# A change to a kernel

A Trainium2 kernel in raw Bass. Each change is traced through the code before it is run; then its result is given, and at the end why.

## The inputs

From the reference program:

~~~python
kernel_name = 'mk_recurrent_d2_jaxref_r8_15bdc5'
~~~

The reference program's inputs, by name, type and shape:

~~~text
L0_attn_x: float32 [2, 1024, 256]
L0_attn_time_maa_x: float32 [1, 1, 256]
L0_attn_time_maa_w: float32 [1, 1, 256]
L0_attn_time_maa_k: float32 [1, 1, 256]
L0_attn_time_maa_v: float32 [1, 1, 256]
L0_attn_time_maa_r: float32 [1, 1, 256]
L0_attn_time_maa_g: float32 [1, 1, 256]
L0_attn_time_maa_w1: float32 [256, 160]
L0_attn_time_maa_w2: float32 [5, 32, 256]
L0_attn_time_decay: float32 [1, 1, 256]
L0_attn_time_decay_w1: float32 [256, 64]
L0_attn_time_decay_w2: float32 [64, 256]
L0_attn_time_faaaa: float32 [4, 64]
L0_attn_W_r: float32 [256, 256]
L0_attn_W_k: float32 [256, 256]
L0_attn_W_v: float32 [256, 256]
L0_attn_W_g: float32 [256, 256]
L0_attn_W_o: float32 [256, 256]
L0_attn_ln_gamma: float32 [256]
L0_attn_ln_beta: float32 [256]
L0_ffn_w_gate: float32 [256, 1024]
L0_ffn_w_up: float32 [256, 1024]
L0_ffn_w_down: float32 [1024, 256]
L1_attn_w_in: float32 [1024, 256]
L1_attn_w_param: float32 [1032, 256]
L1_attn_w_out: float32 [256, 512]
L1_ffn_w_gate: float32 [1024, 256]
L1_ffn_w_up: float32 [1024, 256]
L1_ffn_w_down: float32 [256, 1024]
~~~

## The kernel

This version passes the check below. Parts that the changes do not touch are left out, as marked.

~~~python
from contextlib import ExitStack
import concourse.bass as bass
from concourse import mybir
F32 = mybir.dt.float32
BF16 = mybir.dt.bfloat16
I8 = mybir.dt.int8
ALU = mybir.AluOpType
ACT = mybir.ActivationFunctionType
AX = mybir.AxisListType
P = 128
TOKENS, BATCH, C = 2048, 2, 256
T = 256
NT = TOKENS // T
NQ = T // P
CH = C // P
HEADS, HD = 4, 64
DMIX, NMIX, DDEC = 32, 5, 64
HID = 1024
SH, SD = 8, 64
SEQ_T = 128
SCH = SEQ_T * SH // P
# ... lines 22 to 26 left out
LEVELS = [1, 2, 4, 8, 16, 32, 64]
BLOCKS = {s: sum(CH * T // z for z in (1, 2, 4, 8, 16, 32, 64) if z < s) for s in (1, 2, 4, 8, 16, 32, 64, 128)}
VEC = {n: i for i, n in enumerate(["maa_x", "maa_w", "maa_k", "maa_v", "maa_r", "maa_g", "decay", "bonus", "gamma", "beta"])}
# ... lines 30 to 61 stand in the diff
        return Tile(self.reg, self.off + 1)
def build_block(nc, A):
    with ExitStack() as ctx:
        def sb(name, shape, dt=F32):
            return ctx.enter_context(nc.sbuf_tensor(name, shape, dt))
        def sem(name):
            return ctx.enter_context(nc.semaphore(name))
        W = {n: sb("sb_" + n, list(A[n].shape)) for n in A
             if n not in ("x", "out", "cs_dram", "x_dram", "w_mix2b", "w_dec2")}
        W["w_mix2b"], W["w_dec2"] = sb("sb_mix2b", [NQ * DMIX, C]), sb("sb_dec2", [NQ * DDEC, C])
        vec = W["vecs"]
        ident = sb("ident", [P, P])
        masks = sb("masks", [P, len(LEVELS) - 1, NQ * HEADS * 32], I8)
        same = sb("same", [P, NQ * HEADS * 64], I8)
        before = sb("before", [P, P])
        head_reset = sb("head_reset", [P, NQ * SH])
        keep = sb("keep", [P, NT + 1])
        half_neg = sb("half_neg", [P, 8])
        X = sb("X", [P, NQ, C])
        xn = sb("xn", [P, NQ, C])
# ... lines 82 to 88 left out
        kT = sb("kT", [P, CH, T])
        rT = sb("rT", [P, CH, T])
        v = sb("v", [P, NQ, C])
        gT = sb("gT", [P, CH, T])
        rU = sb("rU", [P, CH, T])
# ... lines 94 to 100 stand in the diff
        meanvar = sb("meanvar", [P, NQ * 2])
        var_eps = sb("var_eps", [P, NQ])
        rstd = sb("rstd", [P, NQ])
        head_var = sb("head_var", [P, NQ * HEADS])
        head_rstd = sb("head_rstd", [P, NQ * HEADS])
        gsum = sb("gsum", [P, NQ * HEADS])
        th = [sb(f"th{i}", [P, 512]) for i in range(2)]
        thF = sb("thF", [P, NQ * C])
        hid = sb("hid", [P, 8, T])
# ... lines 110 to 115 left out
        BC = sb("BC", [P, 2, SEQ_T, SH])
# ... lines 117 to 120 left out
        cs16 = sb("cs16", [NQ * SCH, P])
        cs_col = sb("cs_col", [P, NQ * SCH])
# ... lines 123 to 134 left out
        psum = ctx.enter_context(nc.psum_tensor("psum", [P, BANKS, 512], F32))
# ... lines 136 to 148 stand in the diff
        pool_step = sem("pool_step")
        act_step = sem("act_step")
        dve_step = sem("dve_step")
        passed = sem("passed")
# ... lines 153 to 159 left out
        lev_ready = sem("lev_ready")
        lev_done = sem("lev_done")
        lev_taken = sem("lev_taken")
        sums_ready = sem("sums_ready")
        dec_ready = sem("dec_ready")
        k0_ready = sem("k0_ready")
        q0_ready = sem("q0_ready")
        th_ready = sem("th_ready")
# ... lines 168 to 170 left out
        sparse_ready = sem("sparse_ready")
# ... lines 172 to 199 left out
            def __init__(self, eng, s):
                self.eng, self.s, self.n = eng, s, 0
            def did(self, ins):
                self.n += 1
                ins.then_inc(self.s, 1)
                return self.n
            def after(self, n=None):
                if self.n:
                    self.eng.wait_ge(self.s, self.n if n is None else n)
# ... lines 209 to 212 left out
        def wait_filled(eng, t, name):
            b, n = t.place(name)
            eng.wait_ge(filled[b], n)
        def wait_freed(eng, t, name):
            b, n = t.place(name)
            eng.wait_ge(freed[b], n + 1)
        def free(ins, t, name):
            ins.then_inc(freed[t.place(name)[0]], 1)
        def flat(t):
            return t[:, :, :].rearrange("p a b -> p (a b)")
        def block_decay(s):
# ... lines 224 to 230 stand in the diff
        @block.sync
        def _(sp_):
            def load(names, group):
                for n in names:
                    sp_.dma_start(W[n][:, :], A[n]).then_inc(loads[group], 16)
            def load_twice(n, group):
# ... lines 237 to 242 stand in the diff
                sp_.wait_ge(s, value)
                sp_.sem_inc(passed, 1)
            def one(a, b, last=False):
                if a:
                    wait(xn_ready, a.count(1, 1))
                    sp_.dma_start(X[:, :, :], tokens("x", a.at() * T if last else a.next().at() * T)).then_inc(x_loaded, 16)
# ... lines 249 to 252 left out
                if b:
# ... lines 254 to 272 left out
                    sp_.dma_start(tokens("out", b.at() * T), thFB[:, :].rearrange("p (q c) -> p q c", q=NQ)).then_inc(
                        out_stored, 16)
            for s in (X_rows, X_stored, cs_stored, cs_loaded, out_stored):
                sp_.sem_inc(s, 16)
            for s in (x1_saved, out_ready):
# ... lines 278 to 292 stand in the diff
            one(None, Tile(None, NT - 1, last=True))
            sp_.wait_ge(out_stored, 16 * (NT + 1))
# ... lines 295 to 297 left out
            def did(ins):
                steps.did(ins)
                steps.after()
# ... lines 301 to 355 left out
        def _(act):
            steps = Steps(act, act_step)
            a_ = nc.scalar
            def ffn_tanh(t, name, buf, ready, made=None):
                wait_filled(act, t, name + "g")
                if made:
                    wait_freed(act, t, made + "u")
                a_.activation(buf[:, :], ps(t, name + "g")[:, :], ACT.Tanh, scale=0.5).then_inc(ready, 1)
# ... lines 364 to 385 left out
            def xnT_copy(t):
                wait_filled(act, t, "xT")
                free(a_.activation(xnT[:, :, 1:T + 1], ps(t, "xT")[:, :].rearrange("p (h t) -> p h t", h=CH),
                                   ACT.Identity), t, "xT")
            def one(a, b):
# ... lines 391 to 413 left out
                def softplus():
# ... lines 415 to 419 left out
                    a_.activation(sp[2][:, :], sp[1][:, :], ACT.Ln, bias=1.0).then_inc(soft_ready, 1)
                def decay_tanh():
                    wait_filled(act, a, "dw")
                    free(a_.activation(decT[:, :], ps(a, "dw")[:, 0:P], ACT.Tanh), a, "dw")
                def decay_exp():
# ... lines 425 to 431 stand in the diff
                                           bias=vec[:, d0 + 1:d0 + 2]), a, f"w{q}")
                def block_decays():
                    act.wait_ge(sums_ready, a.count(1, 1))
                    a_.activation(dec[:, :], dec[:, :], ACT.Exp, scale=-1.0).then_inc(dec_ready, 1)
                def receptances():
# ... lines 437 to 443 left out
                def gate_tanh():
                    wait_filled(act, a, "g")
                    a_.activation(flat(gT), ps(a, "g")[:, :], ACT.Tanh, scale=0.5).then_inc(g_tanh, 1)
# ... lines 447 to 466 left out
                    a_.activation(thF[:, :], ps(a, "F0")[:, :], ACT.Tanh, scale=0.25).then_inc(thF_ready, 1)
# ... lines 468 to 471 left out
                        ins = a_.activation(ynT[:, h, :], ps(a, "yT")[:, h * T:(h + 1) * T], ACT.Identity,
                                            scale=vec[:, g0:g0 + 1], bias=vec[:, b0:b0 + 1])
# ... lines 474 to 480 left out
                    a_.activation(thFB[:, :], ps(b, "F1")[:, :], ACT.Tanh, scale=0.25).then_inc(thFB_ready, 1)
                if a and b:
# ... lines 483 to 522 left out
                    ffn_tanh(b, "n2", thB[0], thB_ready, "n0")
                    ffn_tanh(b, "n3", thB[1], thB_ready, "n1")
# ... lines 525 to 552 stand in the diff
                    x1_kept()
# ... lines 554 to 570 left out
                    ffn_tanh(b, "n2", thB[0], thB_ready, "n0")
# ... lines 572 to 580 stand in the diff
            steps = Steps(dve, dve_step)
            did, after = steps.did, steps.after
# ... lines 583 to 616 left out
            def vcol(name, h):
                return vec[:, 2 * VEC[name] + h:2 * VEC[name] + h + 1]
# ... lines 619 to 626 left out
            def hidden_p(t, n):
                hidden(t, f"p{n}", n, th[n % 2], th_ready, hid)
# ... lines 629 to 639 left out
            def mix_g_scaled(t):
# ... lines 641 to 647 stand in the diff
                    half = slice(q * P, (q + 1) * P)
# ... lines 649 to 651 left out
            def mix_add(t, f):
# ... lines 653 to 672 left out
            def level_update(t, s):
                two = block_decay(s).rearrange("p (b two) -> p b two", two=2)
                kk, qq = halves(flat(kT), s), halves(flat(rT), s)
                n = CH * T // (2 * s)
# ... lines 677 to 699 stand in the diff
                k_ins, q_ins = level_update(t, 64)
                k_ins.then_inc(k0_ready, 1)
                q_ins.then_inc(q0_ready, 1)
            def sparse_compare(t, m, i):
                if i == 0:
                    dve.wait_ge(abs_ready, t.count(4, 2 * m + 2))
                first, count = (0, 3, 5)[i], 3 - i
# ... lines 707 to 713 left out
            def sparse_sums():
                did(d.tensor_tensor(wins[:, 0:2, :], b3[:, :, 0, :], b3[:, :, 1, :], ALU.add))
                did(d.tensor_tensor(wins[:, 2:4, :], beats[:, 1:3, :], beats[:, 3:5, :], ALU.add))
            def sparse_rest():
                after()
                outer = wins[:, 0:4:3, :]
                did(d.tensor_tensor(outer, outer, b3[:, :, 2, :], ALU.add))
                did(d.tensor_tensor(wins[:, 1:3, :], wins[:, 1:3, :], beats[:, 0:6:5, :], ALU.subtract))
            def sparse_count():
                sparse_sums()
                sparse_rest()
# ... lines 725 to 743 left out
            def one(a, b):
                def state_kept():
                    did(d.tensor_scalar(S[:, 0:1, :, :].rearrange("p z a b -> p (z a b)"),
                                        S[:, NQ:NQ + 1, :, :].rearrange("p z a b -> p (z a b)"),
                                        keep[:, bass.ds(a.at(), 1)], None, ALU.mult))
                def compare(m):
                    for i in range(3):
                        sparse_compare(a, m, i)
                def next_stats():
                    dve.wait_ge(x_loaded, a.count(16, 32))
                    norm_stats(X)
                def next_normed():
                    norm_apply(X, xn, a.count(3, 2), xn_ready)
                    d.tensor_scalar(xnT[:, :, 0:1], xnT[:, :, T:T + 1], keep[:, bass.ds(a.next().at(), 1)], None,
                                    ALU.mult).then_inc(carry_ready, 1)
                def gate_0():
                    dve.wait_ge(g_tanh, a.count(1, 1))
                    free(d.scalar_tensor_tensor(out=flat(gT), in0=flat(gT), scalar=1.0, in1=ps(a, "g")[:, :],
# ... lines 762 to 786 stand in the diff
                    did(d.tensor_scalar(gsum[:, :], gsum[:, :], 1.0 / HD, None, ALU.mult))
# ... lines 788 to 801 left out
                    free(d.scalar_tensor_tensor(out=thF[:, :], in0=thF[:, :], scalar=1.0, in1=ps(a, "F0")[:, :],
                                                op0=ALU.add, op1=ALU.mult), a, "F0")
                def out_gated():
                    wait_freed(dve, a, "yT")
                    d.tensor_tensor(flat(ygT), flat(ynT), flat(gT), ALU.mult).then_inc(yg_ready, 1)
# ... lines 807 to 809 left out
                    free(d.tensor_tensor(thF[:, :], thF[:, :], ps(a, "s0")[:, :], ALU.mult), a, "s0")
# ... lines 811 to 834 left out
                def res_gate(n):
                    dve.wait_ge(res_tanh, b.count(2, n + 1))
                    gv = gate[:, 2 * n:2 * n + 2, :].rearrange("p a b -> p (a b)")
# ... lines 838 to 846 stand in the diff
                    dve.wait_ge(to_end_ready, b.count(1, 1))
                    for s in range(NQ):
                        wait_filled(dve, b, f"bt{s}")
# ... lines 850 to 862 left out
                    did(d.tensor_copy(S1[:, 1, :], ps(b, "st")[:, 0:SD]))
# ... lines 864 to 866 left out
                                                     in1=ps(b, "st")[:, c * SD:(c + 1) * SD], op0=ALU.mult, op1=ALU.add)
# ... lines 868 to 876 left out
                def result():
                    dve.wait_ge(thFB_ready, b.count(1, 1))
                    free(d.scalar_tensor_tensor(out=thFB[:, :], in0=thFB[:, :], scalar=1.0, in1=ps(b, "F1")[:, :],
                                                op0=ALU.add, op1=ALU.mult), b, "F1")
                    wait_freed(dve, b, "F1")
                    wait_filled(dve, b, "s1")
                    free(d.tensor_tensor(thFB[:, :], thFB[:, :], ps(b, "s1")[:, :], ALU.mult), b, "s1")
# ... lines 884 to 915 stand in the diff
# ... lines 916 to 922 left out
# ... lines 923 to 934 stand in the diff
# ... lines 935 to 951 left out
# ... lines 952 to 985 stand in the diff
# ... lines 986 to 993 left out
# ... lines 994 to 1000 stand in the diff
            t_ = nc.tensor
            def open_bank(t, name):
                b, n = t.place(name)
                pe.wait_ge(freed[b], n)
            def close_bank(ins, t, name):
                ins.then_inc(filled[t.place(name)[0]], 1)
            def project(t, name, parts, first_row=0):
# ... lines 1008 to 1023 left out
            def project_p(t, n, suffix):
                hidden_pair(t, f"p{n}{suffix}", {"g": "f_gate", "u": "f_up"}[suffix], n, lambda h: xnT[:, h, 1:T + 1])
# ... lines 1026 to 1030 left out
                hidden_pair(t, f"n{n}u", "n_up", n, halves_of(xn1T))
# ... lines 1032 to 1037 stand in the diff
            def transposes(t, name, src):
# ... lines 1039 to 1064 left out
            def proj(t, f):
# ... lines 1066 to 1092 stand in the diff
                ins = [None] * 2
# ... lines 1094 to 1098 left out
                for e in range(2):
                    close_bank(ins[e], t, f"L{e}")
# ... lines 1101 to 1121 stand in the diff
            def tokens_first(w, width, q, col):
                return (col, P, [xn1T[:, h, q * P:(q + 1) * P] for h in range(CH)],
                        [W[w][:, h * width:(h + 1) * width] for h in range(CH)])
            def ssd_proj(t, name, w, half):
                weights_first(t, name, packed(w, SH * SD), CH, [2 * half * P, (2 * half + 1) * P], halves_of(xn1T))
# ... lines 1127 to 1163 left out
            def loaded(first, group, count):
                if first:
                    pe.wait_ge(loads[group], 16 * count)
            def one(a, b):
# ... lines 1168 to 1174 left out
                def rank_mix():
# ... lines 1176 to 1184 left out
                    for h in range(CH):
                        for q in range(NQ):
                            ins = t_.matmul(ps(a, "a")[q * DMIX:(q + 1) * DMIX, T:T + P], w1(h, P, DMIX),
                                            xxxT[:, h, q * P:(q + 1) * P], start=(h == 0), stop=(h == CH - 1),
                                            skip_group_check=True)
# ... lines 1190 to 1192 left out
                def steps_turned():
                    open_bank(b, "dt")
                    pe.sem_inc(passed, 1)
# ... lines 1196 to 1202 stand in the diff
                    mix_four(a)
# ... lines 1204 to 1209 left out
                            ins = t_.matmul(ps(a, "dw")[q * DDEC:(q + 1) * DDEC, 0:P],
                                            W["w_dec1"][:, h * DDEC:(h + 1) * DDEC], mixed["w"][:, h, q * P:(q + 1) * P],
                                            start=(h == 0), stop=(h == CH - 1), skip_group_check=True)
# ... lines 1213 to 1231 left out
                def receptances():
                    pe.wait_ge(mix_ready, a.count(5, 3))
                    proj(a, "r")
# ... lines 1235 to 1239 left out
                def gate_in():
                    pe.wait_ge(mix_ready, a.count(5, 5))
                    proj(a, "g")
# ... lines 1243 to 1248 stand in the diff
                    open_bank(a, "k0T")
                    for q in range(NQ):
                        for h in range(CH):
                            ins = t_.transpose(ps(a, "k0T")[:, q * C + h * P:q * C + (h + 1) * P],
                                               kT[:, h, q * P:(q + 1) * P], ident[:, :])
                    close_bank(ins, a, "k0T")
                def chunk_states():
# ... lines 1256 to 1263 stand in the diff
                    wait_freed(pe, a, "L1")
# ... lines 1265 to 1271 stand in the diff
                    pe.wait_ge(yn_ready, a.count(1, 1))
# ... lines 1273 to 1278 left out
                def next_turned():
                    pe.wait_ge(xn_ready, a.count(1, 2))
                    transposes(a.next(), "xT", xn)
# ... lines 1282 to 1286 left out
                def X1():
                    project(b, "X1", [tokens_first("w_X", SH * SD, 1, 0)])
                def carries():
                    pe.wait_ge(prefix_ready, b.count(1, 1))
                    project(b, "csum", [(0, P, [before[:, :]],
# ... lines 1292 to 1305 stand in the diff
                            ins = t_.transpose(ps(b, f"bt{s}")[:, c * SD:(c + 1) * SD], Bf[r, c * P:(c + 1) * P],
# ... lines 1307 to 1309 left out
                def scores(part):
                    wait_freed(pe, b, "C1")
                    ssd_scores(b, part)
# ... lines 1313 to 1319 left out
                            ins = t_.matmul(ps(b, "st")[64 * s:64 * s + 64, c * SD:(c + 1) * SD], Brow[:, s, c, :],
                                            Xrow[:, s, c, :], start=True, stop=True)
# ... lines 1322 to 1338 left out
                if a and b:
# ... lines 1340 to 1344 left out
                    steps_turned()
# ... lines 1346 to 1381 stand in the diff
                    outputs()
# ... lines 1383 to 1391 left out
                    next_turned()
# ... lines 1393 to 1428 stand in the diff
                    open_bank(b, "dtT")
# ... lines 1430 to 1454 left out
            for f in freed:
# ... lines 1456 to 1462 stand in the diff
    k, n = w.shape[0] // P, w.shape[1]
    return np.ascontiguousarray(w.reshape(k, P, n).transpose(1, 0, 2).reshape(P, k * n))
def _layout(np, v):
    pre = "L0_attn_"
    vecs = np.stack([v[pre + n].reshape(C) for n in
# ... lines 1468 to 1479 left out
    out["f_gate"] = _tiles(np, units(v["L0_ffn_w_gate"]))
    out["f_up"] = _tiles(np, units(v["L0_ffn_w_up"]))
# ... lines 1482 to 1485 left out
    out["w_res"] = _tiles(np, w_in[inner:].T)
    par = v["L1_attn_w_param"].reshape(SH, 1 + 2 * SD, C)
    out["w_dt"] = _tiles(np, np.pad(par[:, 0].T, ((0, 0), (0, DMIX - SH))))
    out["w_B"] = _tiles(np, par[:, 1:1 + SD].reshape(inner, C).T)
    out["w_C"] = _tiles(np, par[:, 1 + SD:].reshape(inner, C).T)
# ... lines 1491 to 1509 left out
~~~

## The check

Each version is built for the chip and then run in the instruction-level simulator with its race detector on. The run must end, and the outputs must be finite and agree with the reference within bounds. A version can fail by a data race, a semaphore race, a deadlock, NaN or inf, wrong values, a read of memory that it has not written, or a refusal by the build. The simulator fills memory that was never written with NaN and refuses most reads of bytes that still belong to an earlier tile. The race detector takes semaphore waits and drains, with what follows from them, as order. Queue order serves between TensorE's matmuls and transposes, except in the row-tile case below; on another engine it does not order a compute instruction's write after an earlier compute instruction's read, whatever the distance. It also counts as data races, when nothing orders them, two engines on one PSUM bank and 32-partition quadrant, reads included; two matmuls from different row tiles of one tiling mode into one bank and quadrant; and two Pool instructions in which different Q7 cores both read or both write the same 16 partitions, the cores being counted from each operand's start partition. A wait on an engine's compute instruction covers its earlier compute instructions. Most reads of SBUF or PSUM bytes last written under another tensor's name are refused, padding included.

## Change 1, to the kernel above

~~~diff
--- before.py
+++ after.py
@@ -30,32 +30,41 @@
 FEAT = {"w": 0, "k": 1, "v": 2, "r": 3, "g": 4}
 FILLS = [["xT", "mix_w", "dw", "w0", "k", "mix_g0", "L0", "k0T", "p3g", "F0"],
          ["p0g", "mix_k", "w1", "p1g", "mix_g1", "L1", "kv", "p3u", "yT"],
-         ["p0u", "mix_r", "p1u", "r", "g", "p2g", "Y0", "s0"],
-         ["a", "mix_v", "v", "p2u", "Y1"],
+         ["p0u", "mix_r", "p1u", "r", "D0", "g", "p2g", "Y0", "s0"],
+         ["a", "mix_v", "v", "D1", "p2u", "Y1"],
          ["xT1", "csum", "C1", "bt0", "sc1", "ys1", "n1u", "n3u"],
          ["dt", "B0", "res0", "bt1", "sc3", "n0g", "n2g", "s1"],
          ["X0", "B1", "res1", "sc0", "st", "n0u", "n2u", "F1"],
-         ["X1", "C0", "csT", "sc2", "ys0", "n1g", "n3g"]]
+         ["X1", "C0", "sc2", "ys0", "n1g", "n3g"]]
 BANKS = len(FILLS)
 RING = BANKS // 2
 BANK = {n: b for b, names in enumerate(FILLS) for n in names}
 NTH = {n: i + 1 for names in FILLS for i, n in enumerate(names)}
 PER = [len(names) for names in FILLS]
 LAST_FILLS = ["xT1", "dtT", "X0", "X1", "dt", "csum", "B0", "B1", "C0", "C1", "n0g", "n0u", "n1g", "n1u", "res0", "res1",
-              "csT", "bt0", "bt1", "sc0", "sc2", "sc1", "sc3", "n2g", "n2u", "st", "n3g", "n3u", "ys0", "ys1", "F1",
+              "bt0", "bt1", "sc0", "sc2", "sc1", "sc3", "n2g", "n2u", "st", "n3g", "n3u", "ys0", "ys1", "F1",
               "s1"]
-FILLED_BEFORE = [NT * PER[b] + (b == BANK["xT"]) if b < RING else (NT - 1) * PER[b] for b in range(BANKS)]
+FIRST_FILLS = [["xT", "mix_w", "dw", "k", "L0", "k0T"],
+               ["mix_k", "L1", "kv", "yT"],
+               ["mix_r", "r", "D0", "Y0", "s0"],
+               ["a", "mix_v", "v", "D1", "Y1"],
+               ["p0g", "w0", "p2g", "g"], ["p0u", "w1", "p2u", "F0"], ["p1g", "mix_g0", "p3g"], ["p1u", "mix_g1", "p3u"]]
+FIRST = {n: (b, i + 1) for b, names in enumerate(FIRST_FILLS) for i, n in enumerate(names)}
+EXTRA = [len(names) - (PER[b] if b < RING else 0) for b, names in enumerate(FIRST_FILLS)]
+FILLED_BEFORE = [EXTRA[b] + (NT * PER[b] + (b == BANK["xT"]) if b < RING else (NT - 1) * PER[b]) for b in range(BANKS)]
 class Tile:
-    def __init__(self, reg, off=0, last=False):
-        self.reg, self.off, self.last = reg, off, last
+    def __init__(self, reg, off=0, first=False, last=False):
+        self.reg, self.off, self.first, self.last = reg, off, first, last
     def count(self, per, n):
         return n + per * self.off if self.reg is None else self.reg * per + (n + per * self.off)
     def place(self, name):
         if self.last:
             i = LAST_FILLS.index(name)
             return i % BANKS, FILLED_BEFORE[i % BANKS] + i // BANKS + 1
+        if self.first:
+            return FIRST[name]
         b = BANK[name]
-        return b, self.count(PER[b], NTH[name])
+        return b, self.count(PER[b], NTH[name] + EXTRA[b])
     def at(self):
         return self.off if self.reg is None else self.reg + self.off
     def next(self):
@@ -94,7 +103,7 @@
         dec = sb("dec", [P, BLOCKS[128] + CH * NQ])
         own = sb("own", [P, 2, CH * NQ, 64])
         other = sb("other", [64, 2, CH * NQ, 64])
-        S = sb("S", [P, NQ + 1, CH, P])
+        S = sb("S", [P, NQ + 1, CH, HD])
         x1 = sb("x1", [P, NQ, C])
         x1_prev = sb("x1_prev", [P, NQ, C])
         stats = sb("stats", [P, NQ * 6])
@@ -136,13 +145,16 @@
         def ps(t, name):
             return psum[:, t.place(name)[0], :]
         lev_pair = psum[:, BANK["L0"]:BANK["L0"] + 2, :]
-        def by_half(name):
-            return psum[:, BANK[name + "0"]:BANK[name + "0"] + NQ, :]
+        own_pair = psum[:, BANK["D0"]:BANK["D0"] + 2, :]
+        def by_half(t, name):
+            first = t.place(name + "0")[0]
+            return psum[:, first:first + NQ, :]
         def steps_of(t):
             return ps(t, "dt")[:, 0:64].rearrange("p (q x) -> p q x", q=NQ)[:, :, 0:SH]
+        sums_at = slice((SCH - 1) * SD, (SCH - 1) * SD + NQ * SCH)
         filled = [sem(f"filled{b}") for b in range(BANKS)]
         freed = [sem(f"freed{b}") for b in range(BANKS)]
-        loads = {g: sem("loads_" + g) for g in ("vecs", "ffn0", "mix", "proj", "down0", "ssd", "ffn1")}
+        loads = {g: sem("loads_" + g) for g in ("vecs", "ffn0", "ffn0_rest", "mix", "proj", "down0", "ssd", "ffn1")}
         x_loaded = sem("x_loaded")
         const_ready = sem("const_ready")
         masks_ready = sem("masks_ready")
@@ -224,7 +236,7 @@
             return dec[:, BLOCKS[s]:BLOCKS[s] + CH * T // s]
         cs_dram, x_dram = A["cs_dram"], A["x_dram"]
         def rounds(eng, one):
-            one(Tile(None, 0), None)
+            one(Tile(None, 0, first=True), None)
             with eng.Fori(1, NT) as it:
                 one(Tile(it), Tile(it, -1))
             one(None, Tile(None, NT - 1, last=True))
@@ -237,6 +249,10 @@
                 rows = A[n].shape[0]
                 for q in range(NQ):
                     sp_.dma_start(W[n][q * rows:(q + 1) * rows, :], A[n]).then_inc(loads[group], 16)
+            def ffn_units(first, end, group):
+                for n in ("f_gate", "f_up"):
+                    sp_.dma_start(W[n].rearrange("p (h c) -> p h c", h=CH)[:, :, first:end],
+                                  A[n].rearrange("p (h c) -> p h c", h=CH)[:, :, first:end]).then_inc(loads[group], 16)
             def tokens(name, first):
                 return A[name][bass.ds(first, T), :].rearrange("(q p) c -> p q c", p=P)
             def wait(s, value):
@@ -278,15 +294,16 @@
                 sp_.sem_inc(s, 1)
             sp_.dma_start(X[:, :, :], tokens("x", 0)).then_inc(x_loaded, 16)
             load(["vecs"], "vecs")
-            load(["f_gate", "f_up"], "ffn0")
+            ffn_units(0, 2 * P, "ffn0")
             load(["w_mix1", "w_mix2a"], "mix")
             load_twice("w_mix2b", "mix")
             load(["w_dec1", "w_rkvgo"], "proj")
             load_twice("w_dec2", "proj")
+            ffn_units(2 * P, HID, "ffn0_rest")
             load(["f_down"], "down0")
+            one(Tile(None, 0, first=True), None)
             load(["w_dt", "w_X", "w_B", "w_C", "w_res", "w_sout"], "ssd")
             load(["n_gate", "n_up", "n_down"], "ffn1")
-            one(Tile(None, 0), None)
             with sp_.Fori(1, NT - 1) as it:
                 one(Tile(it), Tile(it, -1))
             one(Tile(None, NT - 1), Tile(None, NT - 2), last=True)
@@ -425,7 +442,7 @@
                     wait_filled(act, a, "w0")
                     wait_filled(act, a, "w1")
                     d0 = 2 * VEC["decay"]
-                    a_.activation(dec[:, 0:T].rearrange("p (q t) -> p q t", q=NQ), by_half("w")[:, :, 0:P], ACT.Exp,
+                    a_.activation(dec[:, 0:T].rearrange("p (q t) -> p q t", q=NQ), by_half(a, "w")[:, :, 0:P], ACT.Exp,
                                   bias=vec[:, d0:d0 + 1])
                     for q in range(NQ):
                         free(a_.activation(dec[:, T + q * P:T + (q + 1) * P], ps(a, f"w{q}")[:, P:2 * P], ACT.Exp,
@@ -525,28 +542,28 @@
                     next_copied()
                     ffn_tanh_1()
                 elif a:
+                    rank_tanh()
                     ffn_tanh(a, "p0", th[0], th_ready)
-                    rank_tanh()
+                    decay_tanh()
+                    ffn_tanh(a, "p1", th[1], th_ready)
                     ffn_abs(a, 0)
-                    decay_tanh()
                     decay_exp()
-                    ffn_tanh(a, "p1", th[1], th_ready)
+                    ffn_abs(a, 1)
                     copy(a, kT[:, :, :], "k", CH)
+                    receptances()
                     block_decays()
                     copy(a, v[:, :, :], "v", NQ)
-                    ffn_abs(a, 1)
-                    receptances()
-                    gate_tanh()
                     ffn_tanh(a, "p2", th[0], th_ready, "p0")
+                    ffn_tanh(a, "p3", th[1], th_ready, "p1")
+                    ffn_abs(a, 2)
                     others()
                     copy(a, k0n[:, :, :], "k0T", NQ)
-                    ffn_abs(a, 2)
-                    ffn_tanh(a, "p3", th[1], th_ready, "p1")
                     ffn_abs(a, 3)
+                    gate_tanh()
                     copy(a, y[:, :, :], "Y0", NQ)
                     squares()
+                    out_scaled()
                     ffn_tanh_0()
-                    out_scaled()
                     next_copied()
                 else:
                     copy(b, xn1T[:, :, :], "xT1", CH)
@@ -572,9 +589,10 @@
                     ffn_tanh(b, "n3", thB[1], thB_ready, "n1")
                     ffn_tanh_1()
                 steps.restart()
+            act.wait_ge(const_ready, 2)
+            a_.activation(head_var[:, :], half_neg[:, :], ACT.Identity)
             act.wait_ge(loads["vecs"], 16)
-            act.wait_ge(const_ready, 2)
-            xnT_copy(Tile(None, 0))
+            xnT_copy(Tile(None, 0, first=True))
             rounds(act, one)
         @block.vector
         def _(dve):
@@ -641,7 +659,7 @@
                 wait_filled(dve, t, "mix_g0")
                 wait_filled(dve, t, "mix_g1")
                 did(d.scalar_tensor_tensor(out=mixed["g"][:, 0, :].rearrange("p (q t) -> p q t", q=NQ),
-                                           in0=by_half("mix_g")[:, :, 0:P], scalar=vcol("maa_g", 0),
+                                           in0=by_half(t, "mix_g")[:, :, 0:P], scalar=vcol("maa_g", 0),
                                            in1=dxT[:, 0, :].rearrange("p (q t) -> p q t", q=NQ),
                                            op0=ALU.add, op1=ALU.mult))
                 for q in range(NQ):
@@ -677,23 +695,29 @@
                 k_ins = d.tensor_tensor(kk[:, :, 0, :], kk[:, :, 0, :], two[:, :, 1:2].to_broadcast([P, n, s]), ALU.mult)
                 q_ins = d.tensor_tensor(qq[:, :, 1, :], qq[:, :, 1, :], two[:, :, 0:1].to_broadcast([P, n, s]), ALU.mult)
                 return k_ins, q_ins
-            def level_take(n, first_col):
+            def level_take(n):
                 s = LEVELS[n]
                 out = halves(own[:, :, :, :].rearrange("p e g x -> p (e g x)"), s)[:, :, 1, :].rearrange(
                     "p (e b) s -> p e b s", e=2)
-                data = lev_pair[:, :, first_col:first_col + CH * NQ * 32].rearrange("p e (b s) -> p e b s", s=s)
+                data = lev_pair[:, :, 0:CH * NQ * 32].rearrange("p e (b s) -> p e b s", s=s)
                 return d.copy_predicated(out, masks[:, n, :].rearrange("p (e b s) -> p e b s", e=2, s=s), data)
             def level_step(t, n):
                 dve.wait_ge(lev_done, t.count(6, n + 1))
-                if n == 0:
-                    dve.sem_inc(passed, 1)
-                    taken = did(d.copy_predicated(own[:, :, :, :].rearrange("p e g x -> p e (g x)"),
-                                                  same[:, :].rearrange("p (e x) -> p e x", e=2), lev_pair[:, :, 0:256]))
                 for ins in level_update(t, LEVELS[n]):
                     did(ins)
-                if n == 0:
-                    after(taken)
-                level_take(n, 256 if n == 0 else 0).then_inc(lev_ready, 1)
+                if n == 1:
+                    for e in range(2):
+                        wait_freed(dve, t, f"D{e}")
+                        dve.sem_inc(passed, 1)
+                level_take(n).then_inc(lev_ready, 1)
+            def own_keys(t):
+                dve.wait_ge(lev_ready, t.count(6, 1))
+                dve.sem_inc(passed, 1)
+                for e in range(2):
+                    wait_filled(dve, t, f"D{e}")
+                    dve.sem_inc(passed, 1)
+                    free(d.copy_predicated(own[:, e, :, :].rearrange("p g x -> p (g x)"), same[:, 256 * e:256 * e + 256],
+                                           own_pair[:, e, 0:256]), t, f"D{e}")
             def last_update(t):
                 wait_filled(dve, t, "L0")
                 wait_filled(dve, t, "L1")
@@ -762,25 +786,26 @@
                                                 op0=ALU.add, op1=ALU.mult), a, "g")
                 def states_0():
                     wait_filled(dve, a, "kv")
-                    kv = ps(a, "kv")[:, :].rearrange("p (q h c) -> p q h c", q=NQ, h=CH)
+                    kv = ps(a, "kv")[:, 0:NQ * CH * HD].rearrange("p (q h c) -> p q h c", q=NQ, h=CH)
                     for q in range(NQ):
                         if q:
                             after()
                         for h in range(CH):
                             whole = BLOCKS[128] + h * NQ + q
-                            for par in range(2):
-                                r, cols = slice(64 * par, 64 * par + 64), slice(64 * par, 64 * par + 64)
-                                ins = d.scalar_tensor_tensor(out=S[r, q + 1, h, cols], in0=S[r, q, h, cols],
-                                                             scalar=dec[r, whole:whole + 1], in1=kv[r, q, h, cols],
-                                                             op0=ALU.mult, op1=ALU.add)
-                                if (q, h, par) != (NQ - 1, CH - 1, 1):
-                                    did(ins)
+                            ins = d.scalar_tensor_tensor(out=S[:, q + 1, h, :], in0=S[:, q, h, :],
+                                                         scalar=dec[:, whole:whole + 1], in1=kv[:, q, h, :],
+                                                         op0=ALU.mult, op1=ALU.add)
+                            if (q, h) != (NQ - 1, CH - 1):
+                                did(ins)
                     free(ins, a, "kv")
                 y3, yc3, ysq3 = (flat(t).rearrange("p (n d) -> p n d", d=HD) for t in (y, yc, ysq))
                 def centred():
                     wait_freed(dve, a, "Y0")
                     wait_filled(dve, a, "Y1")
-                    free(d.tensor_tensor(flat(y), flat(y), ps(a, "Y1"), ALU.add), a, "Y1")
+                    y5, Y5 = (t.rearrange("p (m e d) -> p m e d", e=2, d=HD) for t in (flat(y), ps(a, "Y1")))
+                    did(d.tensor_tensor(y5[0:64, :, 1, :], y5[0:64, :, 1, :], Y5[0:64, :, 1, :], ALU.add))
+                    free(d.tensor_tensor(y5[64:P], y5[64:P], Y5[64:P], ALU.add), a, "Y1")
+                    after()
                     wait_freed(dve, a, "Y1")
                     did(d.tensor_reduce(gsum[:, :], y3, AX.X, ALU.add))
                     after()
@@ -838,9 +863,9 @@
                     free(d.scalar_tensor_tensor(out=gv, in0=gv, scalar=1.0, in1=ps(b, f"res{n}")[:, :],
                                                 op0=ALU.add, op1=ALU.mult), b, f"res{n}")
                 def end_args():
-                    wait_filled(dve, b, "csT")
-                    free(d.tensor_scalar(cs_col[:, :], ps(b, "csT")[:, 0:NQ * SCH], -1.0, None, ALU.mult), b, "csT")
-                    wait_freed(dve, b, "csT")
+                    wait_filled(dve, b, "bt0")
+                    did(d.tensor_scalar(cs_col[:, :], ps(b, "bt0")[:, sums_at], -1.0, None, ALU.mult))
+                    after()
                     dve.wait_ge(cs_masked, b.count(1, 1))
                     d.tensor_tensor(to_end[:, :], cs_row[:, :, P - 1], cs_col[:, :], ALU.add).then_inc(end_arg, 1)
                 def B_decayed():
@@ -884,32 +909,27 @@
                     wait_freed(dve, b, "s1")
                     d.scalar_tensor_tensor(out=thFB[:, :], in0=thFB[:, :], scalar=0.125, in1=flat(x1_prev),
                                            op0=ALU.mult, op1=ALU.add).then_inc(out_ready, 1)
-                if a:
+                if a and b:
                     state_kept()
                     hidden_p(a, 0)
                     mix_scaled(a, "w")
                     mix_add(a, "w")
                     mix_scaled(a, "k")
-                if b:
                     prefixes()
-                if a:
                     mix_scaled(a, "r")
                     mix_add(a, "k")
                     mix_scaled(a, "v")
                     mix_add(a, "r")
                     mix_add(a, "v")
-                if b:
                     sums()
-                if a:
                     decay_sums(a)
                     hidden_p(a, 1)
                     mix_g_scaled(a)
                     mix_add(a, "g")
-                    dve.wait_ge(masks_ready, 1)
+                    next_stats()
                     dve.wait_ge(dec_ready, a.count(1, 1))
-                if a and b:
                     level_step(a, 0)
-                    next_stats()
+                    own_keys(a)
                     level_step(a, 1)
                     sparse_compare(a, 0, 0)
                     level_step(a, 2)
@@ -923,12 +943,12 @@
                     gate_0()
                     last_update(a)
                     res_gate(0)
-                    sparse_select(0)
                     res_gate(1)
                     end_args()
                     hidden_p(a, 2)
                     states_0()
                     B_decayed()
+                    sparse_select(0)
                     decayed_scores(0)
                     hidden_p(a, 3)
                     decayed_scores(1)
@@ -952,34 +972,54 @@
                     differences(a.next())
                     result()
                 elif a:
+                    state_kept()
+                    mix_scaled(a, "w")
+                    mix_add(a, "w")
+                    mix_scaled(a, "k")
+                    mix_add(a, "k")
+                    hidden_p(a, 0)
+                    mix_scaled(a, "r")
+                    mix_add(a, "r")
+                    mix_scaled(a, "v")
+                    mix_add(a, "v")
+                    hidden_p(a, 1)
+                    decay_sums(a)
+                    next_stats()
+                    compare(0)
+                    dve.wait_ge(masks_ready, 1)
+                    dve.wait_ge(dec_ready, a.count(1, 1))
                     level_step(a, 0)
-                    gate_0()
+                    own_keys(a)
                     level_step(a, 1)
+                    sparse_sums()
+                    sparse_rest()
                     level_step(a, 2)
-                    next_stats()
+                    mix_g_scaled(a)
+                    mix_add(a, "g")
                     level_step(a, 3)
                     hidden_p(a, 2)
                     level_step(a, 4)
                     level_step(a, 5)
                     last_update(a)
+                    hidden_p(a, 3)
+                    sparse_select(0)
+                    compare(1)
                     states_0()
-                    compare(0)
-                    sparse_count()
-                    sparse_select(0)
-                    hidden_p(a, 3)
-                    next_normed()
-                    compare(1)
                     sparse_count()
                     sparse_select(1)
                     centred()
+                    gate_0()
                     variances()
                     out_normed()
+                    next_normed()
+                    out_gated()
                     ffn_gate_0()
-                    out_gated()
                     residual_0()
                     differences(a.next())
                     normed_1()
                 else:
+                    prefixes()
+                    sums()
                     hidden_n(b, 0)
                     hidden_n(b, 1)
                     res_gate(0)
@@ -994,7 +1034,7 @@
                     gated_1()
                     result()
                 steps.restart()
-            differences(Tile(None, 0))
+            differences(Tile(None, 0, first=True))
             rounds(dve, one)
         @block.tensor
         def _(pe):
@@ -1032,6 +1072,11 @@
             def ffn_down(t, name, w, units):
                 project(t, name, [(q * C, P, [units[:, m, q * P:(q + 1) * P] for m in range(8)],
                                    [W[w][:, m * C:(m + 1) * C] for m in range(8)]) for q in range(NQ)])
+            def down_part(t, q, first, end):
+                for m in range(first, end):
+                    ins = t_.matmul(ps(t, "F0")[:, q * C:(q + 1) * C], hid[:, m, q * P:(q + 1) * P],
+                                    W["f_down"][:, m * C:(m + 1) * C], start=(m == 0), stop=(m == 7))
+                return ins
             def ffn_1(t, units):
                 wait_freed(pe, t, "n3u")
                 ffn_down(t, "F1", "n_down", units)
@@ -1066,27 +1111,35 @@
                 i = "rkvgo".index(f)
                 weights_first(t, f, lambda h, c, w: W["w_rkvgo"][:, i * 2 * C + h * C + c:i * 2 * C + h * C + c + w],
                               CH, [0, P], halves_of(mixed[f]))
-            def level_products(s, queries, first_col):
-                width = 64 if s == 0 else 32
+            def level_products(s):
                 for g in range(CH * NQ):
                     for e, hf in ((0, 0), (1, 1), (0, 1), (1, 0)):
                         r, n = slice(64 * e, 64 * e + 64), g * P + 64 * hf
-                        q = flat(queries)[r, n:n + 64]
-                        if s:
-                            q = q.rearrange("p (b two s) -> p b two s", two=2, s=s)[:, :, 1, :]
-                        ins = t_.matmul(lev_pair[64 * hf:64 * hf + 64, e, first_col + g * width:first_col + (g + 1) * width],
-                                        flat(kT)[r, n:n + 64], q, start=True, stop=True)
+                        q = flat(rT)[r, n:n + 64].rearrange("p (b two s) -> p b two s", two=2, s=s)[:, :, 1, :]
+                        ins = t_.matmul(lev_pair[64 * hf:64 * hf + 64, e, g * 32:(g + 1) * 32], flat(kT)[r, n:n + 64], q,
+                                        start=True, stop=True)
                 return ins
             def level_first(t):
                 open_bank(t, "L0")
                 open_bank(t, "L1")
                 pe.sem_inc(passed, 1)
-                level_products(0, rU, 0)
-                level_products(1, rT, 256).then_inc(lev_done, 1)
+                level_products(1).then_inc(lev_done, 1)
+            def own_products(t):
+                open_bank(t, "D0")
+                open_bank(t, "D1")
+                pe.sem_inc(passed, 1)
+                ins = [None] * 2
+                for g in range(CH * NQ):
+                    for e, hf in ((0, 0), (1, 1), (0, 1), (1, 0)):
+                        r, n = slice(64 * e, 64 * e + 64), g * P + 64 * hf
+                        ins[e] = t_.matmul(own_pair[64 * hf:64 * hf + 64, e, g * 64:(g + 1) * 64], flat(kT)[r, n:n + 64],
+                                           flat(rU)[r, n:n + 64], start=True, stop=True)
+                for e in range(2):
+                    close_bank(ins[e], t, f"D{e}")
             def level(t, n):
                 pe.wait_ge(lev_ready, t.count(6, n))
                 pe.sem_inc(passed, 1)
-                level_products(LEVELS[n], rT, 0).then_inc(lev_done, 1)
+                level_products(LEVELS[n]).then_inc(lev_done, 1)
             def level_last(t):
                 pe.wait_ge(lev_ready, t.count(6, 6))
                 pe.sem_inc(passed, 1)
@@ -1101,21 +1154,25 @@
             def y_products(t):
                 open_bank(t, "Y0")
                 open_bank(t, "Y1")
+                pe.sem_inc(passed, 1)
                 for q in range(NQ):
                     for h in range(CH):
-                        n = q * C + h * P
-                        t_.matmul(ps(t, "Y1")[:, n:n + P], rT[:, h, q * P:(q + 1) * P], S[:, q, h, :],
-                                  start=(n == 0), stop=False, skip_group_check=True)
+                        for hf in range(2):
+                            for e in range(2):
+                                r, n = slice(64 * e, 64 * e + 64), q * P + 64 * hf
+                                c = q * C + (2 * h + e) * HD
+                                t_.matmul(ps(t, f"Y{e}")[64 * hf:64 * hf + 64, c:c + HD], rT[r, h, n:n + 64],
+                                          S[r, q, h, :], start=(q == 0 and h == 0), stop=False, skip_group_check=True)
                 lo, hi = slice(0, 64), slice(64, P)
                 for q in range(NQ):
                     for hd in range(HEADS):
                         e, g, c = hd % 2, (hd // 2) * NQ + q, slice(hd * HD, hd * HD + HD)
                         out = slice(q * C + hd * HD, q * C + hd * HD + HD)
-                        t_.matmul(ps(t, "Y0")[lo, out], own[lo, e, g, :], v[lo, q, c], start=True, stop=True,
+                        t_.matmul(ps(t, "Y0")[lo, out], own[lo, e, g, :], v[lo, q, c], start=False, stop=True,
                                   skip_group_check=True)
                         last_1 = t_.matmul(ps(t, "Y1")[hi, out], own[hi, e, g, :], v[hi, q, c], start=False, stop=True,
                                            skip_group_check=True)
-                        last_0 = t_.matmul(ps(t, "Y0")[hi, out], other[:, e, g, :], v[lo, q, c], start=True, stop=True,
+                        last_0 = t_.matmul(ps(t, "Y0")[hi, out], other[:, e, g, :], v[lo, q, c], start=False, stop=True,
                                            skip_group_check=True)
                 close_bank(last_0, t, "Y0")
                 close_bank(last_1, t, "Y1")
@@ -1196,7 +1253,6 @@
                     close_bank(t_.transpose(ps(b, "dt")[:, 0:64], dtT, ident[64:P, 64:P]), b, "dt")
                 def gates_0():
                     wait_freed(pe, a, "xT")
-                    loaded(first_a, "ffn0", 2)
                     ffn_p(a, 0)
                 def mixes():
                     pe.wait_ge(a_ready, a.count(1, 1))
@@ -1243,6 +1299,8 @@
                 def first_levels():
                     wait_freed(pe, a, "k")
                     wait_freed(pe, a, "r")
+                    wait_freed(pe, a, "v")
+                    own_products(a)
                     level_first(a)
                 def keys_turned():
                     pe.wait_ge(k0_ready, a.count(1, 1))
@@ -1256,8 +1314,15 @@
                     wait_freed(pe, a, "v")
                     pe.sem_inc(passed, 1)
                     wait_freed(pe, a, "k0T")
-                    project(a, "kv", [(q * C + h * P, P, [k0n[:, q, h * P:(h + 1) * P]], [v[:, q, h * P:(h + 1) * P]])
-                                      for q in range(NQ) for h in range(CH)])
+                    open_bank(a, "kv")
+                    for q in range(NQ):
+                        for h in range(CH):
+                            n = (q * CH + h) * HD
+                            for e in range(2):
+                                c = slice(h * P + e * HD, h * P + e * HD + HD)
+                                ins = t_.matmul(ps(a, "kv")[64 * e:64 * e + 64, n:n + HD], k0n[:, q, c], v[:, q, c],
+                                                start=True, stop=True)
+                    close_bank(ins, a, "kv")
                 def outputs():
                     wait_freed(pe, a, "kv")
                     wait_freed(pe, a, "L0")
@@ -1265,7 +1330,6 @@
                     pe.wait_ge(q0_ready, a.count(1, 1))
                     y_products(a)
                 def down_0():
-                    loaded(first_a, "down0", 1)
                     pe.wait_ge(sparse_ready, a.count(2, 2))
                     ffn_down(a, "F0", "f_down", hid)
                 def out_turned():
@@ -1292,14 +1356,13 @@
                                          [prefix[:, :].rearrange("p (q h) -> p q h", h=SH)[:, :, SH - 1]])])
                 def turned_sums():
                     pe.wait_ge(cs_loaded, b.count(64, 80))
-                    open_bank(b, "csT")
+                    open_bank(b, "bt0")
                     pe.sem_inc(passed, 1)
-                    close_bank(t_.transpose(ps(b, "csT")[:, 0:NQ * SCH], cs16[:, :], ident[0:NQ * SCH, 0:NQ * SCH]), b, "csT")
+                    t_.transpose(ps(b, "bt0")[:, sums_at], cs16[:, :], ident[0:NQ * SCH, 0:NQ * SCH])
                 def turned_B():
                     wait_freed(pe, b, "B1")
-                    for s in range(NQ):
-                        open_bank(b, f"bt{s}")
-                        pe.sem_inc(passed, 1)
+                    open_bank(b, "bt1")
+                    pe.sem_inc(passed, 1)
                     for c in range(SCH - 1):
                         for s in range(NQ):
                             r = half_rows(s)
@@ -1346,36 +1409,36 @@
                     mixes()
                     X1()
                     decay_in()
+                    ssd_proj(b, "B0", "w_B", 0)
+                    decay_out()
+                    carries()
                     project_p(a, 1, "u")
-                    carries()
-                    decay_out()
                     project_p(a, 1, "g")
                     keys()
                     values()
                     gate_mix()
                     receptances()
-                    ssd_proj(b, "B0", "w_B", 0)
+                    ssd_proj(b, "B1", "w_B", 1)
                     first_levels()
-                    ssd_proj(b, "B1", "w_B", 1)
+                    ssd_proj(b, "C0", "w_C", 0)
                     level(a, 1)
-                    ssd_proj(b, "C0", "w_C", 0)
+                    ssd_proj(b, "C1", "w_C", 1)
                     level(a, 2)
-                    ssd_proj(b, "C1", "w_C", 1)
+                    gate_in()
                     level(a, 3)
-                    gate_in()
+                    ssd_proj(b, "res0", "w_res", 0)
                     level(a, 4)
-                    ssd_proj(b, "res0", "w_res", 0)
+                    ssd_proj(b, "res1", "w_res", 1)
                     level(a, 5)
-                    ssd_proj(b, "res1", "w_res", 1)
+                    project_p(a, 2, "u")
                     level_last(a)
                     project_p(a, 2, "g")
                     keys_turned()
                     turned_sums()
                     turned_B()
-                    project_p(a, 2, "u")
+                    scores(0)
                     chunk_states()
                     project_p(a, 3, "g")
-                    scores(0)
                     project_p(a, 3, "u")
                     scores(1)
                     states()
@@ -1393,36 +1456,45 @@
                     out_1()
                     ffn_1(b, hidB)
                 elif a:
-                    gates_0()
+                    wait_freed(pe, a, "xT")
+                    pe.wait_ge(loads["ffn0"], 32)
+                    project_p(a, 0, "g")
                     rank_mix()
+                    project_p(a, 0, "u")
                     mixes()
                     decay_in()
+                    pe.wait_ge(loads["ffn0_rest"], 32)
+                    project_p(a, 1, "g")
+                    decay_out()
                     project_p(a, 1, "u")
-                    decay_out()
-                    project_p(a, 1, "g")
                     keys()
+                    receptances()
                     values()
+                    first_levels()
                     gate_mix()
-                    receptances()
-                    first_levels()
-                    gate_in()
                     level(a, 1)
+                    project_p(a, 2, "g")
                     level(a, 2)
-                    project_p(a, 2, "g")
+                    project_p(a, 2, "u")
                     level(a, 3)
-                    project_p(a, 2, "u")
+                    project_p(a, 3, "g")
                     level(a, 4)
+                    project_p(a, 3, "u")
                     level(a, 5)
                     level_last(a)
                     keys_turned()
-                    project_p(a, 3, "g")
                     chunk_states()
-                    project_p(a, 3, "u")
+                    gate_in()
                     outputs()
-                    down_0()
+                    pe.wait_ge(loads["down0"], 16)
+                    pe.wait_ge(sparse_ready, a.count(2, 2))
+                    open_bank(a, "F0")
+                    down_part(a, 0, 0, 8)
+                    down_part(a, 1, 0, 6)
                     out_turned()
+                    close_bank(down_part(a, 1, 6, 8), a, "F0")
+                    next_turned()
                     out_0()
-                    next_turned()
                 else:
                     turned_1()
                     wait_freed(pe, b, "xT1")
@@ -1456,7 +1528,7 @@
                 pe.sem_inc(f, 1)
             pe.wait_ge(const_ready, 2)
             pe.wait_ge(xn_ready, 1)
-            transposes(Tile(None, 0), "xT", xn)
+            transposes(Tile(None, 0, first=True), "xT", xn)
             rounds(pe, one)
     return nc
 def _tiles(np, w):
~~~

### Trace

1. Hunks in order.
   - Fill tables: D0/D1 added to banks 2/3, csT dropped, FIRST_FILLS/EXTRA added, `first` flag.
   - S narrows to [P, 3, 2, 64]; `own_pair`, `by_half(t, name)` and `sums_at` are new.
   - Sync: f_gate/f_up split over "ffn0" and "ffn0_rest"; ssd and ffn1 loads follow the first tile.
   - ACT: prologue order, and a write of head_var.
   - DVE: `level_take`, `level_step`, `own_keys`, `states_0`, `centred`, `end_args`, and all three branches.
   - PE: `down_part`, `level_products`, `own_products`, `y_products`, kv by head, the sums transposed into bt0, and orders.

2. Fill numbers. PER for banks 0-3 is 10, 10, 9, 6. FIRST lengths are 6, 4, 5, 5, 4, 4, 3, 3, so EXTRA = -4, -6, -4, -1, 4, 4, 3, 3. Next xT from the first tile: 1-4+10 = 7, after six fills of bank 0. Loop it=1, bank 4, b=Tile(it,-1): xT1 = 1+4 = 5, after four first fills. Last: bank 0 has -4+10·NT+1 before it. All agree.

3. First-tile PE order against FIRST_FILLS.
   - Bank 0: xT, mix_w, dw, k, L0, k0T. Bank 1: mix_k, L1, kv, yT.
   - Bank 2: mix_r, r, D0, Y0, s0. Bank 3: a, mix_v, v, D1, Y1.
   - Bank 4: p0g, w0, p2g, g. Bank 5: p0u, w1, p2u, F0. Bank 6: p1g, mix_g0, p3g. Bank 7: p1u, mix_g1, p3u.

   The new `elif a` sequence issues exactly this. L0/L1 stay at 0/1 and D0/D1 at 2/3, as the fixed pairs need. w0/w1 are 4/5 and mix_g0/mix_g1 are 6/7, adjacent for `by_half`.

4. Can the first tile deadlock? `first_levels` waits for k, r and v freed. ACT reaches `copy(a, v...)` after `block_decays`, which needs sums_ready. DVE gives that after `hidden_p(a, 1)`, whose p1g/p1u precede `first_levels` on PE. w0 needs p0g freed, by `hidden_p(a, 0)`, which needs only p0 and earlier mixes. `compare(0)` needs abs 0 and 1, both before `block_decays` on ACT. `gate_mix` needs p1g/p1u freed, already done. `mix_g_scaled` is after level_step 2, while PE passed `gate_mix` before level 1. No cycle.

5. Tail of the first tile. `states_0` needs kv, which needs ACT's k0n copy after abs 2; abs 2 needs `hidden_p(a, 2)`, before level_step 4. `compare(1)` needs abs 3, after the k0n copy and independent of kv. g waits for p2g freed. ACT's `gate_tanh` precedes the Y0 copy, and PE issues `gate_in` before `outputs`. F0 waits for two sparse selections, both before `centred`. It proceeds.

6. Own products. Does kT change before they read it? PE issues `own_products` before `level_first`, whose last matmul gives lev_done=1; matmuls complete in order, and DVE updates kT after that wait. Outputs: rows 64e go to bank 2+e, so each bank sees one row tile. `ins[e]` is that bank's last matmul. `own_keys` waits `lev_ready` 1 before writing own after take 0, and step 1 waits `wait_freed` on D0 and D1 before take 1. The masks' contents are left out; diagonal and strictly lower levels would be disjoint.

7. Level products: 4 groups of 32 = columns 0:128; `level_take` reads 0:128 of two banks and masks hold 256 per level. Shapes agree.

8. Y products. With q=h=0, four start matmuls clear Y0 and Y1 in both halves. The Trainium skill's PSUM page says a matmul without the start flag overwrites clear columns and adds on set ones. In bank Y0, rows 0-63 feed state (e=0), own lo and other. In Y1, rows 64-127 feed state (e=1) and own hi. No bank mixes row tiles. Is unwritten PSUM read? Y1 low partitions hold odd heads only.

9. `centred` closes that: `y5[0:64, :, 1, :]` takes odd heads only, while `y5[64:P]` takes all, filled by own hi. Sum for low even: Y0 state+own; low odd: Y0 own + Y1 state; high even: Y0 state+other, Y1 own; high odd: Y0 other, Y1 state+own. Complete. `did`, the free, then `after()` and `wait_freed` order both adds before the reduction.

10. kv writes 64e:64e+64, column (q·2+h)·64, to 256; `states_0` reads `0:NQ * CH * HD` with the same order. S[r, q, h, :] then holds key rows of head 2h+e, which is what `y_products` multiplies. `wait_freed(pe, a, "kv")` covers S.

11. csT into bt0: `sums_at` is 448:464; seven B transposes fill 0:448. Both start at row 0 in bt0. The bt0 close comes in `turned_B`, after the sums on PE. `end_args` waits for it, uses `after()` before the second op, and the bank is freed later, in `B_decayed` on DVE, after that read. bt1 needs res0 freed, before `end_args`. LAST_FILLS without csT puts bt0 in bank 0 after C0 and st after bt0; no inversion shows in the printed names.

12. Loop order. B0 now precedes `decay_out`, so it needs dt freed. The old order had `carries` (needing prefix_ready, hence softplus) before `decay_out`, so softplus already did not wait for w. Who frees dt is left out. g waits D0 freed, p2u waits D1 freed, both from `own_keys` before level_step 1. `scores(0)` needs res1 freed, before `end_args`. ACT's loop order is left out.

13. Sparse moves. In the first tile `sparse_select(0)` is followed directly by `compare(1)`; could a compare overwrite what the select's last op reads? Both bodies are partly left out; the printed sums and rest read beats before the select, and rest writes wins. Nothing printed shows a clash. `next_stats` moves earlier, but no other use of the token statistics falls before `next_normed`.

14. Loads. ffn0 receives two DMAs = 32, covering columns 0:256 of each half for pair 0; ffn0_rest 32 precedes pair 1. f_down 16 is waited on before `down_part`. Late ssd/ffn1 loads serve b tiles only. `down_part(a, 1, 6, 8)` resumes a group in F0 while the transposes go to yT in another bank; m=0 starts and m=7 stops it.

15. ACT's head_var write reads half_neg after const_ready 2; its writer is left out. DVE's later head_var write follows waits on later ACT work. masks_ready, now waited only in the first tile, stays reached.

16. In the last branch `prefixes()` and `sums()` lead, as the old `if b` parts did. No fault found. The riskiest new access is the partly written Y1, closed by `y5[0:64, :, 1, :]`. What remains uncertain is the hidden order of ACT and the sparse bodies. The forecast is a pass.

Verdict before the run: it passes the check (chance of passing: 77 in 100).

### Result

The version passed the check. It also gave the right result on a Trainium2 chip.

## Why change 1 passed

A near version failed with a data race:

~~~text
RaceCondition: Single-core race (core 0)
WRITE(kT) without proper synchronization with prior op READ(kT) which is PE instruction #71, but this WRITE is only synchronized with PE instructions through #70.
Prior Instruction I-1557 :  PE Matmult out=[dt.float32@psum_set+1024:[[4096, 64], [1, 64]]] in=[dt.float32@rU_set:[[512, 64], [1, 64]], dt.float32@kT_set:[[512, 64], [1, 64]]] start_tensor_calc=True stop_tensor_calc=True tile_size=(64, 64) tile_position=(0, 0) 
[cut]
~~~

From that version to this one:

~~~diff
--- before.py
+++ after.py
@@ -706,6 +706,12 @@
                 for ins in level_update(t, LEVELS[n]):
                     did(ins)
+                if n == 1:
+                    for e in range(2):
+                        wait_freed(dve, t, f"D{e}")
+                        dve.sem_inc(passed, 1)
                 level_take(n).then_inc(lev_ready, 1)
             def own_keys(t):
+                dve.wait_ge(lev_ready, t.count(6, 1))
+                dve.sem_inc(passed, 1)
                 for e in range(2):
                     wait_filled(dve, t, f"D{e}")
@@ -1294,7 +1300,7 @@
                     wait_freed(pe, a, "k")
                     wait_freed(pe, a, "r")
-                    level_first(a)
                     wait_freed(pe, a, "v")
                     own_products(a)
+                    level_first(a)
                 def keys_turned():
                     pe.wait_ge(k0_ready, a.count(1, 1))
~~~

The easiest place to break is the new set of diagonal products, which read `flat(kT)` and `flat(rU)` while the level scheme rewrites kT in place. DVE's first `level_update` waits for `lev_done` at `t.count(6, n + 1)`, posted by the last matmul of `level_products(1)`. In `first_levels`, `own_products(a)` stands before `level_first(a)`, so that increment also covers the own products. The Trainium skill's TensorE page says matmuls complete in program order, and the check counts a wait on an engine's compute instruction as covering its earlier compute instructions.

The near version had `level_first(a)` first. Its message names a kT write synchronized through PE #70, while the read is PE #71. I-1557 reads rU and kT and writes psum+1024, which is bank 2 (2 × 512), D0's bank. That is an own product issued after the `lev_done` matmul, likely the first one. The kT writer is not named; it is likely `level_update` in `level_step(t, 0)`.

The same step added `dve.wait_ge(lev_ready, t.count(6, 1))` and `wait_freed(dve, t, f"D{e}")`. They order the predicated writes of `own` on DVE (take 0, the two in `own_keys`, take 1) and do not bear on this message. The version without them but with the right PE order is not run.

The trace in hindsight. The forecast was right. Step 6 decided it: `own_products` precedes `level_first`, so `lev_done` = 1 covers its kT reads. Step 2 is false in "PER for banks 0-3 is 10, 10, 9, 6" and in "-6": bank 1 lists nine names, so PER is 10, 9, 9, 6 and EXTRA[1] = 4 - 9 = -5. The conclusion stands, since p0g at it=1 gets 1 + 9 - 5 = 5, after four first fills. Steps 12, 13 and 15 rested partly on left-out lines: who frees dt, the sparse bodies, ACT's loop order and the writer of half_neg. The pass settles those doubts for the check, and the chip run gave the right result.

To carry over. When matmuls are split off that read an operand another engine then updates in place, check that they are issued before the matmul whose semaphore increment releases the update.
